# A change to a kernel

A Trainium2 kernel in raw Bass. Each change is traced through the code before it is run; then its result is given, and at the end why.

## The inputs

From the reference program:

~~~python
kernel_name = 'mk_decoder_postln_d1_seqx_r4_8a495b'
~~~

The reference program's inputs, by name, type and shape:

~~~text
x: float32 [4, 512, 256]
ctx_1024: float32 [4, 1601, 256]
L0_attn_in_proj_w: float32 [768, 256]
L0_attn_in_proj_b: float32 [768]
L0_attn_out_proj_w: float32 [256, 512]
L0_attn_out_proj_b: float32 [256]
L0_attn_dyn_w: float32 [240, 256]
L0_attn_dyn_b: float32 [240]
L0_xattn_w_q: float32 [256, 1024]
L0_xattn_w_kv: float32 [256, 2048]
L0_xattn_w_out: float32 [1024, 256]
L0_xattn_b_out: float32 [256]
L0_ffn_Wg: float32 [256, 8]
L0_ffn_W1: float32 [8, 256, 512]
L0_ffn_b1: float32 [8, 512]
L0_ffn_W2: float32 [8, 512, 256]
L0_ffn_b2: float32 [8, 256]
~~~

## The kernel

This version passes the check below. Parts that the changes do not touch are left out, as marked.

~~~python
from contextlib import ExitStack
import concourse.bass as bass
from concourse import mybir
P = 128
F32 = mybir.dt.float32
F32R = mybir.dt.float32r
U32 = mybir.dt.uint32
ALU = mybir.AluOpType
ACT = mybir.ActivationFunctionType
AX = mybir.AxisListType
B, N, E = 4, 512, 256
EC = E // P
NC = N // P
M = 1601
SH_, SD = 16, 16
TAPS, PAD_L = 15, 7
XH, XD = 16, 64
# ... lines 18 to 23 left out
NE, HID, TOPK = 8, 512, 2
HC = HID // P
QKV = 3 * E
DYN = SH_ * TAPS
ALLW = QKV + DYN
HALF = ALLW // 2
EPS = 1e-5
def sems(ctx, nc, names):
    return {n: ctx.enter_context(nc.semaphore(n)) for n in names.split()}
def need(eng, sem, value):
    if not isinstance(value, int) or value > 0:
        eng.wait_ge(sem, value)
def self_attention(nc, a, X, consts, loads, first, x1_hi, x1_lo):
    ident, ones, neghalf = consts["ident"], consts["ones"], consts["neghalf"]
    with ExitStack() as ctx:
        def sb(name, shape, dt=F32):
            return ctx.enter_context(nc.sbuf_tensor("sa_" + name, shape, dt))
# ... lines 41 to 45 left out
        bias = sb("bias", [P, ALLW])
# ... lines 47 to 52 left out
        w_hi = sb("w_hi", [P, EC, ALLW], F32R)
        w_lo = sb("w_lo", [P, EC, ALLW], F32R)
# ... lines 55 to 71 left out
        st = sb("st", [P, B, 6])
        mv = sb("mv", [P, B, 2])
        rstd = sb("rstd", [P, B])
        x1s_hi = sb("x1s_hi", [P, 2, EC, P], F32R)
        x1s_lo = sb("x1s_lo", [P, 2, EC, P], F32R)
        shift = sb("shift", [P, B])
# ... lines 78 to 92 left out
        block = ctx.enter_context(nc.Block())
# ... lines 94 to 159 left out
                nc.gpsimd.tensor_scalar(rstd[:], mv[:, :, 1], EPS, None, ALU.add).then_inc(s["rstd_half"], 1)
                pool.wait_ge(s["rstd_half"], c + 1)
                nc.gpsimd.tensor_tensor(rstd[:], rstd[:], neghalf[:, 0:B], ALU.pow).then_inc(s["rstd_done"], 1)
                nc.gpsimd.tensor_scalar(shift[:], mv[:, :, 0], -1.0, None, ALU.mult).then_inc(s["shift_half"], 1)
# ... lines 164 to 195 left out
        def _(pe):
# ... lines 197 to 275 left out
            steps = dict(P=(project, 1), C=(turn_cat, -1), O=(project_out, -1), X=(turn_x1, -2), K=(first_key, -1),
                         L=(first_key, -2))
# ... lines 278 to 281 left out
        def _(act):
# ... lines 283 to 318 left out
            def normalise(c):
                act.wait_ge(s["shift_done"], c + 1)
                for t in range(B):
                    nc.scalar.activation(X[:, t * NC + c], y[:, t], ACT.Identity, bias=shift[:, t:t + 1], scale=rstd[:, t:t + 1])\
                        .then_inc(s["x1_done"], 1)
            firsts = ((first.wa_hi[:], loads.wa_raw[:], "wa_in"), (first.ctx_hi[:, 0], loads.ctx_raw[:, 0], "ctx_in"),
                      (first.ctx_hi[:, 1], loads.ctx_raw[:, 1], "ctx_in"), (first.wb_hi[:], loads.wb_raw[:], "wb_in"))
            def split_first(c, j):
                if c < NC - 1:
                    return
                hi, raw, arrived = firsts[j]
# ... lines 330 to 355 left out
            steps = dict(P=(take, 1), C=(high_cat, -1), X=(high_x1, -2), T=(exp_taps, 0), E=(exp_scores, 0), S=(split_x, 2),
                         Q=(give_queries, 1), N=(normalise, -1), D=(split_first, 0), K=(high_key, -1), L=(high_key, -2))
            run(steps, "C0 X0 L1 C1 T P0 E X1 L2 C2 P1 D0 X2 L3 C3 S P2 D1 X3 P3 D2 Q K0 N D3")
        @block.vector
        def _(dve):
            done = [0]
            def link(ins):
                done[0] += 1
                ins.then_inc(s["step"], 1)
                dve.wait_ge(s["step"], done[0])
# ... lines 366 to 396 left out
            def tap_maxima(c):
                dve.wait_ge(s["qkv_ready"], 2 * B * (c + 1))
                logits = qkv[:, c % 2, :, QKV:ALLW].rearrange("p t (h k) -> p t h k", k=TAPS)
# ... lines 400 to 456 left out
            def statistics(c):
                for t in range(B):
                    ins = nc.vector.bn_aggr(mv[:, t], st[:, t])
                ins.then_inc(s["var_ready"], 1)
# ... lines 461 to 467 left out
            def low_key(c, j):
# ... lines 469 to 473 left out
                nc.vector.tensor_tensor(first.k_lo[:, cols], ps_qkv[:, j % 2, skip:CW], first.k_hi[:, cols].bitcast(F32),
                                        ALU.subtract).then_inc(s["key_lo"], 1)
            steps = dict(W=(split_out, 0), A=(attend, 0), M=(tap_maxima, 1), C=(low_cat, -1), R=(residual, -1),
                         V=(statistics, -1), X=(low_x1, -2), K=(low_key, -1), L=(low_key, -2))
# ... lines 478 to 484 stand in the diff
VALUES_FIRST = 5
def pexp_buffer(t):
    return NPB - 1 if t == MT - 1 else t % (NPB - 1)
def maxima_of(p):
    return [[("MX", p, c, h, q) for h in range(2)] for c in range(4) for q in range(NC)]
def first_keys(p):
    return [("K", p, 0), ("Q", p), ("K", p, 1)]
def first_round():
    steps = [("LDC",), ("LDA",), ("LDB",), ("X1",)] + [("V", t) for t in range(VALUES_FIRST)] + [("Q", 0)]
# ... lines 494 to 499 left out
def block(p, more, maxima, tail):
    steps = []
    def some(k):
        for _ in range(k):
            if maxima:
                steps.extend(maxima.pop(0))
    for t in range(MT):
        some(MX_BEFORE[t])
        steps.append(("S", p, t))
        some(MX_BEHIND[t])
        before, behind = more.get(t, ((), ()))
        steps.extend(before)
        if t % 2 == 1 and t >= 3:
            steps += [("PV", p, t - 3), ("PV", p, t - 2)]
        steps.extend(behind)
    some(len(maxima))
    steps += [("PV", p, t) for t in range(MT - 3, MT)]
    return steps + tail
def chain(p, back, at=3):
    return {at: ([("RS", p)], []), at + 1: ([], [("R1", p, 0)]), at + 2: ([], [("R1", p, 1)]), at + 3: ([], [("R1", p, 2)]),
            at + 4: ([], [("R1", p, 3), ("R2", p)]), at + 5: ([], [("R3", p), ("R4", p)]),
            at + 6: ([], [("OP", p, 0, back), ("OP", p, 1, back)])}
def join(*parts):
    out = {}
    for part in parts:
        for t, (before, behind) in part.items():
            b, e = out.get(t, ((), ()))
            out[t] = (list(b) + list(before), list(e) + list(behind))
    return out
def one_round(first=False, batch_ends=False, last=False):
    own = {1: ([], [("K", 1, 2), ("K", 1, 3)])}
    loads = {0: ([], ([] if last else [("LDB",)]) + [("LDA",)]), 10: ([], [("WA",)])}
# ... lines 532 to 542 stand in the diff
    return steps + block(1, join(nxt, values, chain(0, 0)), maxima_of(0), tail)
class Count:
    def __init__(self, before, steps, prev):
        self.before, self.here, self.prev, self.jobs, self.njobs = before, {}, prev, {}, 0
        self.prologue = not prev
        self.total = {}
        for st in steps:
            for k in self.keys(st, None):
                self.total[k] = self.total.get(k, 0) + 1
# ... lines 552 to 557 left out
        if st[0] in RING_JOBS:
# ... lines 559 to 563 left out
    def of(self, key):
        return self.before.get(key, 0) + self.here.get(key, 0)
    def slot(self):
        return self.njobs % RING
    def job(self, st):
        if st in self.jobs:
            slot, n = self.jobs[st]
            return slot, self.before.get("ring%d" % slot, 0) + n
        slot, n = self.prev[st]
        return slot, self.before.get("ring%d" % slot, 0) + n
# ... lines 574 to 584 left out
        for st in steps:
# ... lines 586 to 606 left out
class FirstLoads:
    def __init__(self, nc, ctx):
        self.ctx_raw, self.wa_raw, self.wb_raw = (
            ctx.enter_context(nc.sbuf_tensor(n, shape, F32))
            for n, shape in (("ctx_raw", [P, EC, M]), ("wa_raw", [P, WA_W]), ("wb_raw", [P, WB_W])))
        self.xbo = ctx.enter_context(nc.sbuf_tensor("xbo", [P, E], F32))
        self.sems = sems(ctx, nc, "ctx_in wa_in wb_in xbo_in")
    def start(self, sp, a):
# ... lines 615 to 617 left out
        sp.dma_start(self.wa_raw[:], a["pack_a"][QUADS - 1]).then_inc(self.sems["wa_in"], 16)
        sp.dma_start(self.wb_raw[:], a["pack_b"][QUADS - 1]).then_inc(self.sems["wb_in"], 16)
class FirstOperands:
    def __init__(self, nc, ctx, prefix):
        def sb(name, shape):
            return ctx.enter_context(nc.sbuf_tensor(prefix + name, shape, F32R))
        self.ctx_hi, self.ctx_lo = sb("ctx_hi", [P, EC, M]), sb("ctx_lo", [P, EC, M])
        self.wa_hi, self.wa_lo = sb("wa_hi", [P, WA_W]), sb("wa_lo", [P, WA_W])
# ... lines 626 to 640 stand in the diff
    def start(self, sp, a):
        sp.dma_start(self.wg[:], a["Wg"].rearrange("(k p) e -> p k e", p=P)).then_inc(self.sems["small_in"], 16)
        sp.dma_start(self.b1c[:], a["pack_e"][:, :, WW:].rearrange("e p c -> p e c")).then_inc(self.sems["small_in"], 16)
        for e in range(STG):
            self.load(sp, a, e)
def cross_attention(nc, a, X, consts, loads, first, ahead, x1_hi, x1_lo):
    ctx_raw, wa_raw, wb_raw = loads.ctx_raw, loads.wa_raw, loads.wb_raw
    ident, ones = consts["ident"], consts["ones"]
    with ExitStack() as ctx:
        def sb(name, shape, dt=F32):
            return ctx.enter_context(nc.sbuf_tensor("xa_" + name, shape, dt))
# ... lines 652 to 661 left out
        total = [sb(f"total{p}", [P, 2, N]) for p in range(2)]
        parts = sb("parts", [P, 2, NC, 4])
        negmax = sb("negmax", [P, NC, P])
        pv_sb, sums, inv, att = (sb(x, [P, N]) for x in ("pv_sb", "sums", "inv", "att"))
        att_hi, att_lo = sb("att_hi", [P, N], F32R), sb("att_lo", [P, N], F32R)
        ps_s = ctx.enter_context(nc.psum_tensor("ps_s", [P, 2, 2, N], F32))
# ... lines 668 to 677 stand in the diff
        def w_a(t, part, k):
            at = (k * P, EC * P + k * P, 2 * EC * P + k * 2 * P)[part]
            return t[:, at:at + (2 * P if part == 2 else P)]
# ... lines 681 to 684 left out
        def w_out(t, p):
            at = EC * 4 * P + p * E
# ... lines 687 to 700 left out
        def _(sp):
            def handle(i, n, st):
# ... lines 703 to 717 left out
                elif kind == "X1":
                    if not n.prologue:
                        slot, c = n.job(("K", 1, 3))
                        sp.wait_ge(filled[slot], c)
                    for dst, src in ((xh, x1_hi), (xl, x1_lo)):
                        sp.dma_start(dst[:].bitcast(F32), src[bass.ds(next_batch(i), 1)]
# ... lines 724 to 729 stand in the diff
            def take_bank(n):
                r = n.slot()
                need(pe, drained[r], n.of("ring%d" % r))
                return r
# ... lines 734 to 737 left out
            def handle(i, n, st):
# ... lines 739 to 752 left out
                elif kind == "PV":
# ... lines 754 to 761 left out
                    for h in range(2):
                        at = (2 * p + h) * XD
# ... lines 764 to 786 left out
                elif kind == "MX":
                    p, c, h, q = st[1:]
                    r = take_bank(n)
                    if not n.prologue:
                        kr, kc = n.job(("K", p, c))
                        pe.wait_ge(drained[kr], kc)
                    if c == 0:
                        qr, qc = n.job(("Q", p))
                        pe.wait_ge(drained[qr], qc)
                    nc.tensor.matmul(ps_ring[:, r, 0:CW], q_hi[p][half(h), q * P:(q + 1) * P],
                                     k_hi[p][half(h), KC0[c]:KC0[c] + CW], start=True, stop=True)\
# ... lines 798 to 804 stand in the diff
                    ins.then_inc(filled[r], 1)
                elif kind == "V":
                    t = st[1]
                    r = take_bank(n)
                    m, ms = rows(t), slice(t * P, t * P + rows(t))
# ... lines 810 to 812 left out
                elif kind == "RS":
# ... lines 814 to 816 left out
                    for h in range(2):
                        ins = nc.tensor.matmul(ps_ring[half(h), r, :], ones[:, 0:XD], total[p][:, h, :],
                                               start=True, stop=True)
                    ins.then_inc(filled[r], 1)
# ... lines 821 to 832 stand in the diff
            pe.wait_ge(s["ones_set"], 1)
            walk(pe, handle)
        @block.scalar
        def _(act):
            def handle(i, n, st):
# ... lines 838 to 851 left out
                elif kind == "K":
                    p, c = st[1:]
                    r = n.slot()
                    act.wait_ge(filled[r], n.of("ring%d" % r) + 1)
                    skip = 3 * CW - KC0[3] if c == 3 else 0
                    nc.scalar.copy(k_hi[p][:, KC0[c] + skip:KC0[c] + CW], ps_ring[:, r, skip:CW])\
                        .then_inc(s["k_hi_done"], 1)
                elif kind == "Q":
                    p = st[1]
# ... lines 861 to 867 stand in the diff
                    nc.scalar.copy(sums[:], ps_ring[:, r, :]).then_inc(drained[r], 1)
                elif kind == "R3":
                    act.wait_ge(s["att_done"], n.of("R3") + 1)
                    nc.scalar.copy(att_hi[:], att[:]).then_inc(s["att_hi_done"], 1)
                elif kind == "SH":
# ... lines 873 to 895 left out
        def add(eng, engine, n, st):
# ... lines 897 to 905 left out
        def _(pool):
            def handle(i, n, st):
                kind = st[0]
                if kind == "PV" and st[2] >= 1:
                    if not adds_on_vector(i, st[1]):
                        add(pool, nc.gpsimd, n, st)
                elif kind == "V" and st[1] == 0 and n.prologue:
                    pool.wait_ge(s["xbo_in"], 16)
                    for b in range(B):
# ... lines 915 to 920 stand in the diff
                    nc.gpsimd.tensor_tensor(ctx_lo[:, k], ctx_raw[:, k], ctx_hi[:, k].bitcast(F32), ALU.subtract)\
                        .then_inc(s["ctx_lo_done"], 1)
                elif kind == "WA":
                    pool.wait_ge(s["wa_hi_done"], n.of("WA") + 1)
                    nc.gpsimd.tensor_tensor(wa_lo[:], wa_raw[:], wa_hi[:].bitcast(F32), ALU.subtract)\
# ... lines 926 to 932 left out
        def _(dve):
# ... lines 934 to 940 left out
            def handle(i, n, st):
# ... lines 942 to 962 left out
                elif kind == "MX":
                    p, c, h, q = st[1:]
                    r = n.slot()
                    dve.wait_ge(filled[r], n.of("ring%d" % r) + 1)
                    nc.vector.tensor_reduce(parts[:, h, q, c:c + 1], ps_ring[:, r, 0:CW], AX.X, ALU.max)\
                        .then_inc(drained[r], 1)
                elif kind == "SH":
                    p = st[1]
                    r, c = n.job(("MX", p, 3, 1, NC - 1))
# ... lines 972 to 978 stand in the diff
                        dve.wait_ge(drained[r], c)
                        need(dve, s["att_done"], n.of("R2"))
                    cs = slice(st[2] * N // 4, (st[2] + 1) * N // 4)
                    nc.vector.reciprocal(inv[:, cs], sums[:, cs]).then_inc(s["inv_ready"], 1)
                elif kind == "R2":
                    dve.wait_ge(s["inv_ready"], n.of("R1"))
                    dve.wait_ge(s["pv_copied"], n.of("R2") + 1)
                    need(dve, s["att_ready"], n.of("R4"))
                    nc.vector.tensor_tensor(att[:], pv_sb[:], inv[:], ALU.mult).then_inc(s["att_done"], 1)
# ... lines 988 to 991 left out
                elif kind == "OP":
                    p, j, back = st[1:]
# ... lines 994 to 998 left out
                    nc.vector.tensor_tensor(xs, ps_ring[:, r, :], xs, ALU.add).then_inc(drained[r], 1)
            walk(dve, handle)
ASG = TOPK * B * NC
NBK = B * N * TOPK // P + NE - 1
YROWS = TOPK * B * N + NBK * P
def experts(nc, a, X, consts, ahead, out):
# ... lines 1005 to 1021 stand in the diff
        with ExitStack() as short:
            def tmp(name, shape, dt=F32):
                return short.enter_context(nc.sbuf_tensor("ex_" + name, shape, dt))
            probs = tmp("probs", [P, T, NE])
            gred = tmp("gred", [P, T])
# ... lines 1027 to 1038 left out
            place = tmp("place", [P, T, NE])
# ... lines 1040 to 1051 left out
            with ExitStack() as gate_only:
                xT_f = gate_only.enter_context(nc.sbuf_tensor("ex_xT_f", [P, 2, EC, P], F32))
                b1_row = gate_only.enter_context(nc.sbuf_tensor("ex_b1_row", [NE, HID], F32))
            val_q = tmp("val_q", [P, ASG, 2, NBK], BF16)
        xg = sb("xg", [P, 3, E])
# ... lines 1057 to 1081 stand in the diff
        block = ctx.enter_context(nc.Block())
        def tiles(b):
            return slice(NC * b, NC * (b + 1))
        @block.sync
        def _(sp):
            sp.dma_start(b2_all[:].rearrange("p e n -> p (e n)"),
                         a["b2"].rearrange("(o e) n -> o (e n)", o=1).broadcast_to([P, NE * E])).then_inc(s["b2_in"], 16)
            sp.wait_ge(s["b1_turned"], 1)
            sp.dma_start(ahead.b1_rows.rearrange("o (e n) -> (o e) n", e=NE), b1_row[:]).then_inc(s["b1_out"], 16)
# ... lines 1091 to 1101 stand in the diff
                sp.wait_ge(s_out[r], 16 * ((NBK - r + 2) // 3))
            for b in range(B):
                for j in range(TOPK):
                    src = ybuf[j * B * N + b * N:j * B * N + (b + 1) * N].rearrange("(t p) e -> p t e", p=P)
                    sp.dma_start(back[:, j * T + NC * b:j * T + NC * (b + 1), :], src).then_inc(back_in[b], 16)
# ... lines 1107 to 1111 left out
        def _(pool):
# ... lines 1113 to 1115 left out
            nc.gpsimd.iota(col[:], pattern=[[0, 1]], base=1, channel_multiplier=1, allow_small_or_imprecise_dtypes=True)
            nc.gpsimd.iota(spare[:], pattern=[[P, NBK]], base=TOPK * B * N + 1, channel_multiplier=1,
                           allow_small_or_imprecise_dtypes=True)
            nc.gpsimd.iota(steps16[:], pattern=[[0, NE], [P, T]], base=0, channel_multiplier=0,
# ... lines 1120 to 1126 stand in the diff
                pool.wait_ge(s["rstd_half"], b + 1)
                nc.gpsimd.tensor_tensor(rstd[:, tiles(b)], rstd[:, tiles(b)], neghalf[:, 0:NC], ALU.pow)\
                    .then_inc(s["rstd_ready"], 1)
                nc.gpsimd.tensor_scalar(shift[:, tiles(b)], mv[:, tiles(b), 0], -1.0, None, ALU.mult)\
                    .then_inc(s["shift_half"], 1)
                pool.wait_ge(s["rstd_ready"], b + 1)
                pool.wait_ge(s["shift_half"], b + 1)
                nc.gpsimd.tensor_tensor(shift[:, tiles(b)], shift[:, tiles(b)], rstd[:, tiles(b)], ALU.mult)\
                    .then_inc(s["shift_ready"], 1)
            def low_weights(e):
# ... lines 1137 to 1143 stand in the diff
                    pool.wait_ge(s["xb_tr"], q - 2)
                nc.gpsimd.indirect_dma_start(xg[:, q % 3, :], None, x2,
                                             bass.IndirectOffsetOnAxis(ap=gidx[:, q:q + 1], axis=0))\
                    .then_inc(g_in[q % 3], 16)
# ... lines 1148 to 1151 left out
            pool.wait_ge(s["x2_out"], 16 * B)
            pool.wait_ge(s["list_ready"], 1)
            for q in range(3):
                gather(q)
            for q in range(NBK):
                if q + 3 < NBK:
# ... lines 1158 to 1165 stand in the diff
                    pool.wait_ge(s["first_scaled"], t + 1)
                    nc.gpsimd.tensor_tensor(X[:, t], X[:, t], back[:, t], ALU.add).then_inc(s["first_added"], 1)
            add_first(0)
# ... lines 1169 to 1183 left out
        @block.tensor
        def _(pe):
            pe.wait_ge(ahead.sems["small_in"], 32)
            for c in range(HC):
# ... lines 1188 to 1205 stand in the diff
            pe.wait_ge(s["mask_ready"], 1)
            nc.tensor.matmul(ps_h[:, 0, 0:T * NE], ones[:], mask[:].rearrange("p t e -> p (t e)"), start=True, stop=True)\
                .then_inc(s["rank_mm"], 1)
            nc.tensor.matmul(ps_h[:, 1, 0:T * NE], below[:], mask[:].rearrange("p t e -> p (t e)"), start=True, stop=True)\
                .then_inc(s["rank_mm"], 1)
# ... lines 1211 to 1245 left out
            def second_layer(q):
# ... lines 1247 to 1250 left out
                for n, (h, w, c) in enumerate(terms):
                    if n == 2 * HC:
                        pe.wait_ge(s["h_done"], q + 1)
                    at = EC * HID + c * E
# ... lines 1255 to 1269 left out
        def _(act):
            def take_weights(e):
                act.wait_ge(raw_in[e % STG], 16 * (e // STG + 1))
                nc.scalar.copy(w_hi[:, e], w_raw[e % STG][:]).then_inc(s["w_hi_done"], 1)
            def normalise(b, ready, sem):
                act.wait_ge(ready, b + 1)
                for t in range(NC * b, NC * (b + 1)):
                    nc.scalar.activation(X[:, t], X[:, t], ACT.Identity, bias=shift[:, t:t + 1], scale=rstd[:, t:t + 1])\
# ... lines 1278 to 1299 stand in the diff
                nc.scalar.copy(xb_hi[:], ps_x[:, q % 2, 0:E]).then_inc(s["xb_hi_done"], 1)
            def high_h(q):
                act.wait_ge(s["h_tr"], q + 1)
                need(act, s["y_mm"], q)
                nc.scalar.activation(h_hi[:], ps_t[:, q % 2], ACT.Relu).then_inc(s["h_hi_done"], 1)
            act.wait_ge(s["list_ready"], 1)
            take_x(0)
            for q in range(NBK):
# ... lines 1308 to 1315 stand in the diff
                    nc.scalar.mul(back[:, t], back[:, t], norm[:, t, 0:1]).then_inc(s["first_scaled"], 1)
            scale_first(0)
            scale_first(1)
# ... lines 1319 to 1323 left out
        def _(dve):
            done = [0]
            def link(ins):
                done[0] += 1
                ins.then_inc(s["step"], 1)
                dve.wait_ge(s["step"], done[0])
            def statistics(t0, sem):
                for t in range(t0, t0 + NC):
                    ins = nc.vector.bn_stats(st_[:, t], X[:, t])
                link(ins)
                for t in range(t0, t0 + NC):
                    ins = nc.vector.bn_aggr(mv[:, t], st_[:, t])
# ... lines 1336 to 1357 stand in the diff
            link(nc.vector.tensor_tensor(probs[:], probs[:], over_experts(gred[:]), ALU.mult))
            for t in range(T):
                ins = nc.vector.max(top[:, t], probs[:, t])
# ... lines 1361 to 1370 left out
            nc.vector.tensor_tensor(mask[:], hot[:, 0], hot[:, 1], ALU.add).then_inc(s["mask_ready"], 1)
# ... lines 1372 to 1397 left out
            link(nc.vector.tensor_reduce(pos[:], picked[:].rearrange("p j t e -> p (j t) e"), AX.X, ALU.add))
            ROUND = 12582912.0
            link(nc.vector.tensor_scalar(quo[:], pos[:], -63.5, 1.0 / P, ALU.add, ALU.mult))
            link(nc.vector.tensor_scalar(quo[:], quo[:], ROUND, ROUND, ALU.add, ALU.subtract))
            link(nc.vector.scalar_tensor_tensor(out=rem[:], in0=quo[:], scalar=-float(P), in1=pos[:],
                                                op0=ALU.mult, op1=ALU.add))
            link(nc.vector.tensor_tensor(one_q[:], iota[:, 0:NBK].unsqueeze(1).broadcast_to([P, ASG, NBK]),
                                         quo[:].unsqueeze(2).broadcast_to([P, ASG, NBK]), ALU.is_equal))
            nc.vector.tensor_scalar(val_q[:, :, 0], one_q[:], col[:], None, ALU.mult).then_inc(s["val_done"], 1)
            nc.vector.tensor_tensor(val_q[:, :, 1], one_q[:], iota_a[:].unsqueeze(2).broadcast_to([P, ASG, NBK]), ALU.mult)\
                .then_inc(s["val_done"], 1)
            for n in range(0, ASG, 8):
                if n >= 16:
                    dve.wait_ge(s["table_step"], n // 8 - 1)
# ... lines 1412 to 1472 left out
            for b in range(B):
# ... lines 1474 to 1478 left out
                statistics(NC * b, s["fvar"])
def build(nc, a, out):
    with ExitStack() as ctx:
        X = ctx.enter_context(nc.sbuf_tensor("X", [P, B * NC, E], F32))
# ... lines 1483 to 1494 stand in the diff
    import numpy as np
    f = {k: np.asarray(v) for k, v in i.items()}
    q, k = f["L0_xattn_w_q"], f["L0_xattn_w_kv"][:, :XH * XD]
# ... lines 1498 to 1536 left out
~~~

## The check

Each version is built for the chip and then run in the instruction-level simulator with its race detector on. The run must end, and the outputs must be finite and agree with the reference within bounds. A version can fail by a data race, a semaphore race, a deadlock, NaN or inf, wrong values, a read of memory that it has not written, or a refusal by the build. The simulator fills memory that was never written with NaN and refuses most reads of bytes that still belong to an earlier tile.

## Change 1, to the kernel above

~~~diff
--- before.py
+++ after.py
@@ -478,7 +478,7 @@
             tap_maxima(0)
             run(steps, "A0 X0 L1 C0 C1 A2 A1 X1 L2 R0 C2 A3 W X2 L3 R1 C3 X3 R2 A4 R3 V A5 M K0")
 RING = 3
-RING_JOBS = ("K", "Q", "MX", "SH", "V", "RS", "OP")
+RING_JOBS = ("K", "Q", "MX", "SH", "V", "RS", "OP", "TX", "GT")
 NPB = 7
 MX_BEFORE = (0, 0, 1, 0, 0, 0, 0, 0, 0, 0, 1, 0, 1)
 MX_BEHIND = (1, 1, 1, 1, 1, 1, 1, 1, 1, 1, 1, 1, 1)
@@ -532,11 +532,17 @@
     if batch_ends:
         loads = join(loads, {0: ([], [("LDC",)]), 2: ([], [("X1",)]), 5: ([], [("CX", 0)]), 8: ([], [("CX", 1)])})
     tail = [("SH", 1)] + ([] if last else first_keys(0))
+    if last:
+        loads = join(loads, {0: ([], [("ST", 0)]), 3: ([], [("ST", 1)]), 11: ([], [("ST", 2)])})
     steps = block(0, join(own, loads, {} if first else chain(1, 1)), maxima_of(1), tail)
     if last:
-        end = [("RS", 1)] + [("R1", 1, k) for k in range(4)] + [("R2", 1), ("R3", 1), ("R4", 1),
-                                                               ("OP", 1, 0, 0), ("OP", 1, 1, 0)]
-        return steps + block(1, chain(0, 0, at=5), [], end)
+        end = [("RS", 1), ("FR", 0), ("FM", 0), ("FH", 0), ("FR", 1), ("FL", 0), ("FM", 1), ("FH", 1), ("OP", 1, 0, 0),
+               ("FL", 1), ("OP", 1, 1, 0)]
+        head = {t: ([], [("NM", NC * t + k) for k in range(NC)]) for t in range(B - 1)}
+        head = join(head, {3: ([], [("TX", 0), ("WX", 0)]), 5: ([], [("GT", 0), ("TX", 1)]),
+                           6: ([], [("WX", 1)]), 7: ([], [("GT", 1), ("TX", 2), ("TX", 3)]),
+                           9: ([], [("GT", 2), ("GT", 3), ("TX", 4), ("TX", 5)]), 11: ([], [("GT", 4), ("GT", 5)])})
+        return steps + block(1, join(chain(0, 0, at=5), head), [], end)
     nxt = {1: ([], [("K", 0, 2), ("K", 0, 3)]), 6: ([], [("WB",)])}
     values = {t: ([], [("V", t - 3), ("V", t - 2)]) for t in range(3, MT, 2)}
     tail = [("SH", 0)] + [("V", t) for t in range(MT - 3, MT)] + first_keys(1)
@@ -626,15 +632,23 @@
         self.wb_hi, self.wb_lo = sb("wb_hi", [P, WB_W]), sb("wb_lo", [P, WB_W])
         self.k_hi, self.k_lo = sb("k_hi0", [P, M]), sb("k_lo0", [P, M])
 STG = 2
+EARLY = 2
+DONE = (B - 1) * NC
 WW = EC * HID + HC * E
 class Ahead:
-    def __init__(self, nc, ctx):
+    def __init__(self, nc, ctx, w_all):
         def sb(name, shape):
             return ctx.enter_context(nc.sbuf_tensor("ex_" + name, shape, F32, side="right"))
+        T = B * NC
+        self.w_all = w_all
+        self.x2 = nc.dram_tensor("x2", [B * N, E], F32, kind="Internal").ap()
+        self.st, self.mv, self.rstd, self.shift = sb("st", [P, T, 6]), sb("mv", [P, T, 2]), sb("rstd", [P, T]), sb("shift", [P, T])
+        self.logits = sb("logits", [P, T, NE])
         self.raw = [sb(f"raw{u}", [P, WW]) for u in range(STG)]
         self.b1c, self.wg = sb("b1c", [P, NE, HC]), sb("wg", [P, EC, NE])
         self.b1_rows = nc.dram_tensor("b1_rows", [1, NE * HID], F32, kind="Internal").ap()
-        self.sems = sems(ctx, nc, "raw_in0 raw_in1 small_in")
+        self.sems = sems(ctx, nc, "raw_in0 raw_in1 small_in w_hi_done w_lo_half lo_pool var_ready rstd_half rstd_ready shift_half "
+                                  "shift_ready x_done x2_out")
         self.raw_in = [self.sems[f"raw_in{u}"] for u in range(STG)]
     def load(self, sp, a, e):
         sp.dma_start(self.raw[e % STG][:], a["pack_e"][e][:, 0:WW]).then_inc(self.raw_in[e % STG], 16)
@@ -668,10 +682,13 @@
         ps_pv = ctx.enter_context(nc.psum_tensor("ps_pv", [P, N], F32))
         ps_ring = ctx.enter_context(nc.psum_tensor("ps_ring", [P, RING, 512], F32))
         s = sems(ctx, nc, "ones_set zero_set scores_ready exp_done pv_done add_done pv_copied att_ready "
-                          "k_hi_done q_hi_done shift_ready x1_in ctx_hi_done ctx_lo_done "
+                          "k_hi_done q_hi_done maxima_in x1_in ctx_hi_done ctx_lo_done "
                           "wa_hi_done wa_lo_done wb_hi_done wb_lo_done att_done att_hi_done bias_added filled0 filled1 filled2 "
                           "drained0 drained1 drained2 inv_ready")
         s.update(loads.sems)
+        s.update(sems(ctx, nc, "fin_inv fin_att fin_hi fin_lo stats_done"))
+        ah = ahead.sems
+        xT_g = [negmax[:].rearrange("p c n -> p (c n)"), total[0][:, 0, :]]
         filled = [s[f"filled{r}"] for r in range(RING)]
         drained = [s[f"drained{r}"] for r in range(RING)]
         block = ctx.enter_context(nc.Block())
@@ -724,6 +741,14 @@
                                      .rearrange("b p k n -> p (b k) n")).then_inc(s["x1_in"], 16)
                     if n.prologue:
                         ahead.start(sp, a)
+                elif kind == "NM" and st[1] % NC == NC - 1:
+                    t = st[1] + 1
+                    sp.wait_ge(ah["x_done"], t)
+                    sp.dma_start(ahead.x2.rearrange("(t p) e -> p t e", p=P)[:, t - NC:t, :], X[:, t - NC:t, :])\
+                        .then_inc(ah["x2_out"], 16)
+                elif kind == "WX":
+                    sp.wait_ge(ah["lo_pool"], st[1] + 1)
+                    ahead.load(sp, a, st[1] + STG)
             walk(sp, handle)
         @block.tensor
         def _(pe):
@@ -798,7 +823,7 @@
                         .then_inc(filled[r], 1)
                 elif kind == "SH":
                     r = take_bank(n)
-                    pe.wait_ge(s["shift_ready"], 2 * (n.of("SH") + 1))
+                    pe.wait_ge(s["maxima_in"], 2 * (n.of("SH") + 1))
                     for q in range(NC):
                         ins = nc.tensor.matmul(ps_ring[:, r, q * P:(q + 1) * P], negmax[:, q, :], ident[:],
                                                start=True, stop=True)
@@ -821,12 +846,36 @@
                 elif kind == "OP":
                     p, j = st[1:3]
                     r = take_bank(n)
-                    pe.wait_ge(s["att_ready"], n.of("R4"))
+                    if n.of("FL"):
+                        pe.wait_ge(s["fin_lo"], j + 1)
+                    else:
+                        pe.wait_ge(s["att_ready"], n.of("R4"))
                     for q in range(2):
                         cs = slice((2 * j + q) * P, (2 * j + q + 1) * P)
                         terms = [(att_hi[:, cs], w_out(wa_hi, p)), (att_lo[:, cs], w_out(wa_hi, p)),
                                  (att_hi[:, cs], w_out(wa_lo, p))]
                         ins = project(ps_ring[:, r, q * E:(q + 1) * E], terms)
+                    ins.then_inc(filled[r], 1)
+                elif kind == "TX":
+                    u = st[1]
+                    r = take_bank(n)
+                    pe.wait_ge(ah["x_done"], 2 * u + 2)
+                    for j in range(2):
+                        for k in range(EC):
+                            ins = nc.tensor.transpose(ps_ring[:, r, (EC * j + k) * P:(EC * j + k + 1) * P],
+                                                      X[:, 2 * u + j, k * P:(k + 1) * P], ident[:])
+                    ins.then_inc(filled[r], 1)
+                elif kind == "GT":
+                    u = st[1]
+                    r = take_bank(n)
+                    if u == 0:
+                        pe.wait_ge(ah["small_in"], 32)
+                    tr, tc = n.job(("TX", u))
+                    pe.wait_ge(drained[tr], tc)
+                    for j in range(2):
+                        for k in range(EC):
+                            ins = nc.tensor.matmul(ps_ring[:, r, j * NE:(j + 1) * NE], xT_g[u % 2][:, (EC * j + k) * P:(EC * j + k + 1) * P],
+                                                   ahead.wg[:, k], start=k == 0, stop=k == EC - 1)
                     ins.then_inc(filled[r], 1)
             def t_of(n):
                 return n.here.get("S", 0) % 2
@@ -861,7 +910,25 @@
                     r = n.slot()
                     act.wait_ge(filled[r], n.of("ring%d" % r) + 1)
                     nc.scalar.copy(q_hi[p][:], ps_ring[:, r, :]).then_inc(s["q_hi_done"], 1)
-                elif kind == "RS":
+                elif kind == "NM":
+                    t = st[1]
+                    if t == 0:
+                        act.wait_ge(ah["shift_ready"], B - 1)
+                    nc.scalar.activation(X[:, t], X[:, t], ACT.Identity, bias=ahead.shift[:, t:t + 1], scale=ahead.rstd[:, t:t + 1])\
+                        .then_inc(ah["x_done"], 1)
+                elif kind == "TX":
+                    u = st[1]
+                    r = n.slot()
+                    act.wait_ge(filled[r], n.of("ring%d" % r) + 1)
+                    if u >= 2:
+                        gr, gc = n.job(("GT", u - 2))
+                        act.wait_ge(filled[gr], gc)
+                    nc.scalar.copy(xT_g[u % 2], ps_ring[:, r, :]).then_inc(drained[r], 1)
+                elif kind == "FH":
+                    cs = slice(st[1] * N // 2, (st[1] + 1) * N // 2)
+                    act.wait_ge(s["fin_att"], st[1] + 1)
+                    nc.scalar.copy(att_hi[:, cs], att[:, cs]).then_inc(s["fin_hi"], 1)
+                elif kind == "RS" and n.here.get("RS", 0) < 2:
                     r = n.slot()
                     act.wait_ge(filled[r], n.of("ring%d" % r) + 1)
                     need(act, s["inv_ready"], n.of("R1"))
@@ -915,6 +982,29 @@
                         ins = nc.gpsimd.tensor_tensor(X[:, b * NC:(b + 1) * NC], X[:, b * NC:(b + 1) * NC],
                                                       loads.xbo[:].unsqueeze(1).broadcast_to([P, NC, E]), ALU.add)
                     ins.then_inc(s["bias_added"], 1)
+                elif kind == "ST" and st[1] == B - 2:
+                    ts = slice(0, DONE)
+                    pool.wait_ge(ah["var_ready"], B - 1)
+                    nc.gpsimd.tensor_scalar(ahead.rstd[:, ts], ahead.mv[:, ts, 1], EPS, None, ALU.add).then_inc(ah["rstd_half"], B - 1)
+                    pool.wait_ge(ah["rstd_half"], B - 1)
+                    nc.gpsimd.tensor_tensor(ahead.rstd[:, ts], ahead.rstd[:, ts], consts["neghalf"][:, ts], ALU.pow)\
+                        .then_inc(ah["rstd_ready"], B - 1)
+                    nc.gpsimd.tensor_scalar(ahead.shift[:, ts], ahead.mv[:, ts, 0], -1.0, None, ALU.mult)\
+                        .then_inc(ah["shift_half"], B - 1)
+                    pool.wait_ge(ah["rstd_ready"], B - 1)
+                    pool.wait_ge(ah["shift_half"], B - 1)
+                    nc.gpsimd.tensor_tensor(ahead.shift[:, ts], ahead.shift[:, ts], ahead.rstd[:, ts], ALU.mult)\
+                        .then_inc(ah["shift_ready"], B - 1)
+                elif kind == "WX":
+                    x = st[1]
+                    pool.wait_ge(ahead.raw_in[x % STG], 16)
+                    nc.gpsimd.tensor_copy(ahead.w_all[:, x, 0], ahead.raw[x % STG][:]).then_inc(ah["w_hi_done"], 1)
+                    pool.wait_ge(ah["w_hi_done"], x + 1)
+                    for k in range(2):
+                        cs = slice(k * WW // 2, (k + 1) * WW // 2)
+                        nc.gpsimd.tensor_tensor(ahead.w_all[:, x, 1, cs], ahead.raw[x % STG][:, cs],
+                                                ahead.w_all[:, x, 0, cs].bitcast(F32), ALU.subtract)\
+                            .then_inc(ah["lo_pool" if k else "w_lo_half"], 1)
                 elif kind == "CX" and st[1] == 0:
                     k = st[1]
                     pool.wait_ge(s["ctx_hi_done"], n.of("CX") + 1)
@@ -972,7 +1062,47 @@
                     dve.wait_ge(drained[r], c)
                     for h, col in ((0, 0), (1, XD)):
                         nc.vector.tensor_reduce(negmax[:, :, col:col + 1], parts[:, h], AX.X, ALU.max, negate=True)\
-                            .then_inc(s["shift_ready"], 1)
+                            .then_inc(s["maxima_in"], 1)
+                elif kind == "ST":
+                    b = st[1]
+                    if b == 0:
+                        r, c = n.job(("OP", 0, 1, 0))
+                        dve.wait_ge(drained[r], c)
+                    for t in range(NC * b, NC * (b + 1)):
+                        ins = nc.vector.bn_stats(ahead.st[:, t], X[:, t])
+                    ins.then_inc(s["stats_done"], 1)
+                    dve.wait_ge(s["stats_done"], b + 1)
+                    for t in range(NC * b, NC * (b + 1)):
+                        ins = nc.vector.bn_aggr(ahead.mv[:, t], ahead.st[:, t])
+                    ins.then_inc(ah["var_ready"], 1)
+                elif kind == "GT":
+                    u = st[1]
+                    r = n.slot()
+                    dve.wait_ge(filled[r], n.of("ring%d" % r) + 1)
+                    nc.vector.tensor_copy(ahead.logits[:, 2 * u:2 * u + 2].rearrange("p t e -> p (t e)"), ps_ring[:, r, 0:2 * NE])\
+                        .then_inc(drained[r], 1)
+                elif kind == "FR":
+                    cs = slice(st[1] * N // 2, (st[1] + 1) * N // 2)
+                    r, c = n.job(("RS", 1))
+                    if st[1] == 0:
+                        dve.wait_ge(filled[r], c)
+                        need(dve, s["att_done"], n.of("R2"))
+                    nc.vector.reciprocal(inv[:, cs], ps_ring[:, r, cs]).then_inc(drained[r] if st[1] else s["fin_inv"], 1)
+                elif kind == "FM":
+                    cs = slice(st[1] * N // 2, (st[1] + 1) * N // 2)
+                    if st[1] == 0:
+                        dve.wait_ge(s["fin_inv"], 1)
+                    else:
+                        r, c = n.job(("RS", 1))
+                        dve.wait_ge(drained[r], c)
+                    dve.wait_ge(s["pv_copied"], n.of("COPY"))
+                    need(dve, s["att_ready"], n.of("R4"))
+                    nc.vector.tensor_tensor(att[:, cs], pv_sb[:, cs], inv[:, cs], ALU.mult).then_inc(s["fin_att"], 1)
+                elif kind == "FL":
+                    cs = slice(st[1] * N // 2, (st[1] + 1) * N // 2)
+                    dve.wait_ge(s["fin_hi"], st[1] + 1)
+                    nc.vector.tensor_tensor(att_lo[:, cs], att[:, cs], att_hi[:, cs].bitcast(F32), ALU.subtract)\
+                        .then_inc(s["fin_lo"], 1)
                 elif kind == "R1":
                     if st[2] == 0:
                         r, c = n.job(("RS", st[1]))
@@ -1005,17 +1135,17 @@
     ident, ones, neghalf = consts["ident"], consts["ones"], consts["neghalf"]
     T = B * NC
     BF16 = mybir.dt.bfloat16
-    x2 = nc.dram_tensor("x2", [B * N, E], F32, kind="Internal").ap()
+    x2 = ahead.x2
     ybuf = nc.dram_tensor("ybuf", [YROWS, E], F32, kind="Internal").ap()
     with ExitStack() as ctx:
         def sb(name, shape, dt=F32):
             return ctx.enter_context(nc.sbuf_tensor("ex_" + name, shape, dt))
-        w_hi = sb("w_hi", [P, NE, WW], F32R)
-        w_lo = sb("w_lo", [P, NE, WW], F32R)
+        sb("w_room", [P, NE, 2, WW], F32R)
+        w_all = ahead.w_all
+        w_hi, w_lo = w_all[:, :, 0], w_all[:, :, 1]
         wg, b1c, w_raw, raw_in = ahead.wg, ahead.b1c, ahead.raw, ahead.raw_in
         b1_all, b2_all = sb("b1_all", [P, NE, HID]), sb("b2_all", [P, NE, E])
-        st_, mv, rstd = sb("st", [P, T, 6]), sb("mv", [P, T, 2]), sb("rstd", [P, T])
-        shift = sb("shift", [P, T])
+        st_, mv, rstd, shift, logits = ahead.st, ahead.mv, ahead.rstd, ahead.shift, ahead.logits
         norm = sb("norm", [P, T, TOPK])
         gidx, sidx = sb("gidx", [P, NBK], U32), sb("sidx", [P, NBK], U32)
         eidi = sb("eidi", [P, NBK], U32)
@@ -1057,25 +1187,22 @@
         xb_hi, xb_lo = sb("xb_hi", [P, E], F32R), sb("xb_lo", [P, E], F32R)
         h_f, h_hi, h_lo = sb("h_f", [P, HID]), sb("h_hi", [P, HID], F32R), sb("h_lo", [P, HID], F32R)
         y_sb = sb("y_sb", [P, 3, E])
-        back = w_hi[:, 0:4, :].bitcast(F32).rearrange("p a (b e) -> p (a b) e", e=E)
+        back = w_all[:, 0:2].bitcast(F32).rearrange("p a s (b e) -> p (a s b) e", e=E)
         ps_x = ctx.enter_context(nc.psum_tensor("ps_x", [P, 2, 512], F32))
         ps_h = ctx.enter_context(nc.psum_tensor("ps_h", [P, 2, HID], F32))
         ps_t = ctx.enter_context(nc.psum_tensor("ps_t", [P, 2, HID], F32))
         ps_y = ctx.enter_context(nc.psum_tensor("ps_y", [P, 2, 512], F32))
-        s = sems(ctx, nc, "w_hi_done lo_pool lo_dve var_ready rstd_half rstd_ready shift_half shift_ready x_done x2_out xT_tr "
-                          "xT_act xT_dve gate_mm gate_sub gate_exp b1_tr b1_turned b1_out b1_in b2_in consts_done mask_ready rank_mm "
+        s = sems(ctx, nc, "lo_dve xT_tr logits_in "
+                          "xT_act gate_mm gate_sub gate_exp b1_tr b1_turned b1_out b1_in b2_in consts_done mask_ready rank_mm "
                           "digits_ready one_q_done one_r_done val_done table_step list_ready step "
                           "g_in0 g_in1 g_in2 s_out0 s_out1 s_out2 xb_tr xb_hi_done xb_done "
                           "h_mm h_copied h_tr h_hi_done h_done y_mm y_copied back_in0 back_in1 back_in2 back_in3 first_added "
                           "first_scaled fvar frstd_half frstd fshift_half fshift fdone stored")
-        BY_POOL, BY_DVE = (0, 1, 2, 5, 6, 7), (3, 4)
-        ACT_TILES = NC * 2
+        BY_POOL, BY_DVE = (0, 1, 2, 3, 6, 7), (4, 5)
+        s.update(ahead.sems)
         def lo_done(eng, experts_done):
             need(eng, s["lo_pool"], sum(e < experts_done for e in BY_POOL))
             need(eng, s["lo_dve"], sum(e < experts_done for e in BY_DVE))
-        def xT_done(eng, tiles_done):
-            need(eng, s["xT_act"], min(tiles_done, ACT_TILES))
-            need(eng, s["xT_dve"], tiles_done - ACT_TILES)
         g_in = [s["g_in0"], s["g_in1"], s["g_in2"]]
         s_out = [s["s_out0"], s["s_out1"], s["s_out2"]]
         back_in = [s[f"back_in{b}"] for b in range(B)]
@@ -1091,11 +1218,10 @@
             sp.wait_ge(s["b1_out"], 16)
             sp.dma_start(b1_all[:].rearrange("p e n -> p (e n)"), ahead.b1_rows.broadcast_to([P, NE * HID]))\
                 .then_inc(s["b1_in"], 16)
-            for b in range(B):
-                sp.wait_ge(s["x_done"], NC * (b + 1))
-                sp.dma_start(x2.rearrange("(t p) e -> p t e", p=P)[:, tiles(b), :], X[:, tiles(b), :])\
-                    .then_inc(s["x2_out"], 16)
-            for e in range(STG, NE):
+            sp.wait_ge(s["x_done"], T)
+            sp.dma_start(x2.rearrange("(t p) e -> p t e", p=P)[:, tiles(B - 1), :], X[:, tiles(B - 1), :])\
+                .then_inc(s["x2_out"], 16)
+            for e in range(STG + EARLY, NE):
                 lo_done(sp, e - STG + 1)
                 ahead.load(sp, a, e)
             for r in range(3):
@@ -1120,7 +1246,7 @@
                            allow_small_or_imprecise_dtypes=True)
             nc.gpsimd.affine_select(out=below[:], in_=ones[:], compare_op=ALU.is_gt, fill=0.0, base=0,
                                     pattern=[[1, P]], channel_multiplier=-1).then_inc(s["consts_done"], 1)
-            for b in range(B):
+            for b in range(B - 1, B):
                 pool.wait_ge(s["var_ready"], b + 1)
                 nc.gpsimd.tensor_scalar(rstd[:, tiles(b)], mv[:, tiles(b), 1], EPS, None, ALU.add)\
                     .then_inc(s["rstd_half"], 1)
@@ -1137,7 +1263,7 @@
                 pool.wait_ge(s["w_hi_done"], e + 1)
                 nc.gpsimd.tensor_tensor(w_lo[:, e], w_raw[e % STG][:], w_hi[:, e].bitcast(F32), ALU.subtract)\
                     .then_inc(s["lo_pool"], 1)
-            for e in BY_POOL[:3]:
+            for e in BY_POOL[EARLY:4]:
                 low_weights(e)
             def gather(q):
                 if q >= 3:
@@ -1158,8 +1284,8 @@
                     gather(q + 3)
                 if q >= 1:
                     scatter(q - 1)
-                if q in (1, 2, 4):
-                    low_weights(BY_POOL[{1: 3, 2: 4, 4: 5}[q]])
+                if q in (1, 3):
+                    low_weights(BY_POOL[{1: 4, 3: 5}[q]])
             scatter(NBK - 1)
             def add_first(b):
                 for t in range(NC * b, NC * (b + 1)):
@@ -1188,18 +1314,18 @@
                 ins = nc.tensor.transpose(ps_y[0:NE, 1, c * P:(c + 1) * P], b1c[:, :, c], ident[:])
             ins.then_inc(s["b1_tr"], 1)
             def gate(t):
-                xT_done(pe, t + 1)
+                pe.wait_ge(s["xT_act"], t - DONE + 1)
                 for k in range(EC):
-                    ins = nc.tensor.matmul(ps_t[:, 0, t * NE:(t + 1) * NE], xT_f[:, t % 2, k], wg[:, k],
+                    ins = nc.tensor.matmul(ps_t[:, 0, (t - DONE) * NE:(t - DONE + 1) * NE], xT_f[:, t % 2, k], wg[:, k],
                                            start=k == 0, stop=k == EC - 1)
                 ins.then_inc(s["gate_mm"], 1)
-            for t in range(T):
+            for t in range(DONE, T):
                 pe.wait_ge(s["x_done"], t + 1)
-                xT_done(pe, t - 1)
+                need(pe, s["xT_act"], t - DONE - 1)
                 for k in range(EC):
                     ins = nc.tensor.transpose(ps_x[:, t % 2, k * P:(k + 1) * P], X[:, t, k * P:(k + 1) * P], ident[:])
                 ins.then_inc(s["xT_tr"], 1)
-                if t >= 1:
+                if t > DONE:
                     gate(t - 1)
             gate(T - 1)
             pe.wait_ge(s["consts_done"], 1)
@@ -1278,22 +1404,17 @@
                         .then_inc(sem, 1)
             def take_turned(b):
                 for t in range(NC * b, NC * (b + 1)):
-                    act.wait_ge(s["xT_tr"], t + 1)
-                    need(act, s["gate_mm"], t - 1)
+                    act.wait_ge(s["xT_tr"], t - DONE + 1)
+                    need(act, s["gate_mm"], t - DONE - 1)
                     nc.scalar.copy(xT_f[:, t % 2].rearrange("p k n -> p (k n)"), ps_x[:, t % 2, 0:E]).then_inc(s["xT_act"], 1)
-            take_weights(0)
-            normalise(0, s["shift_ready"], s["x_done"])
-            normalise(1, s["shift_ready"], s["x_done"])
-            take_turned(0)
-            normalise(2, s["shift_ready"], s["x_done"])
-            take_turned(1)
-            normalise(3, s["shift_ready"], s["x_done"])
-            take_weights(1)
             take_weights(2)
+            normalise(B - 1, s["shift_ready"], s["x_done"])
+            take_turned(B - 1)
+            take_weights(3)
             act.wait_ge(s["gate_sub"], 1)
             nc.scalar.activation(probs[:], probs[:], ACT.Exp).then_inc(s["gate_exp"], 1)
-            take_weights(3)
             take_weights(4)
+            take_weights(5)
             def take_x(q):
                 act.wait_ge(s["xb_tr"], q + 1)
                 need(act, s["h_mm"], q)
@@ -1308,8 +1429,8 @@
                 if q + 1 < NBK:
                     take_x(q + 1)
                 high_h(q)
-                if q in (1, 2, 4):
-                    take_weights({1: 5, 2: 6, 4: 7}[q])
+                if q in (1, 3):
+                    take_weights({1: 6, 3: 7}[q])
             def scale_first(b):
                 act.wait_ge(back_in[b], 16 * TOPK)
                 for t in range(NC * b, NC * (b + 1)):
@@ -1336,22 +1457,17 @@
                 ins.then_inc(sem, 1)
             def over_experts(x):
                 return x.unsqueeze(2).broadcast_to([P, T, NE])
-            for b in range(B):
-                statistics(NC * b, s["var_ready"])
+            statistics(DONE, s["var_ready"])
             dve.wait_ge(s["b1_tr"], 1)
             nc.vector.tensor_copy(b1_row[:], ps_y[0:NE, 1, :]).then_inc(s["b1_turned"], 1)
-            for t in range(ACT_TILES, T):
-                dve.wait_ge(s["xT_tr"], t + 1)
-                need(dve, s["gate_mm"], t - 1)
-                nc.vector.tensor_copy(xT_f[:, t % 2].rearrange("p k n -> p (k n)"), ps_x[:, t % 2, 0:E]).then_inc(s["xT_dve"], 1)
             def low_weights(e):
                 dve.wait_ge(s["w_hi_done"], e + 1)
                 nc.vector.tensor_tensor(w_lo[:, e], w_raw[e % STG][:], w_hi[:, e].bitcast(F32), ALU.subtract)\
                     .then_inc(s["lo_dve"], 1)
-            dve.wait_ge(s["gate_mm"], T)
-            logits = ps_t[:, 0, 0:T * NE].rearrange("p (t e) -> p t e", e=NE)
-            link(nc.vector.tensor_reduce(gred[:], logits, AX.X, ALU.max))
-            nc.vector.tensor_tensor(probs[:], logits, over_experts(gred[:]), ALU.subtract).then_inc(s["gate_sub"], 1)
+            dve.wait_ge(s["gate_mm"], NC)
+            link(nc.vector.tensor_copy(logits[:, DONE:T].rearrange("p t e -> p (t e)"), ps_t[:, 0, 0:NC * NE]))
+            link(nc.vector.tensor_reduce(gred[:], logits[:], AX.X, ALU.max))
+            nc.vector.tensor_tensor(probs[:], logits[:], over_experts(gred[:]), ALU.subtract).then_inc(s["gate_sub"], 1)
             dve.wait_ge(s["gate_exp"], 1)
             link(nc.vector.tensor_reduce(gred[:], probs[:], AX.X, ALU.add))
             link(nc.vector.reciprocal(gred[:], gred[:]))
@@ -1483,12 +1599,14 @@
         consts = {n: ctx.enter_context(nc.sbuf_tensor(n, [P, P], F32)) for n in ("ident", "ones", "neghalf")}
         x1_hi = nc.dram_tensor("x1_hi", [B, P, EC, N], F32, kind="Internal").ap()
         x1_lo = nc.dram_tensor("x1_lo", [B, P, EC, N], F32, kind="Internal").ap()
+        with ExitStack() as place:
+            w_all = place.enter_context(nc.sbuf_tensor("ex_w", [P, NE, 2, WW], F32R))
         with ExitStack() as early:
             loads = FirstLoads(nc, early)
             with ExitStack() as place:
                 first = FirstOperands(nc, place, "first_")
             self_attention(nc, a, X, consts, loads, first, x1_hi, x1_lo)
-            ahead = Ahead(nc, ctx)
+            ahead = Ahead(nc, ctx, w_all)
             cross_attention(nc, a, X, consts, loads, first, ahead, x1_hi, x1_lo)
         experts(nc, a, X, consts, ahead, out)
 def layout(i):
~~~

### Trace

1. Hunks in order.
- RING_JOBS gains TX and GT.
- The last round gains ST, NM, TX, GT and WX, and an FR/FM/FH/FL tail.
- Ahead gains w_all, x2, st, mv, rstd, shift, logits and semaphores.
- Cross attention renames shift_ready to maxima_in and views xT_g over negmax and total[0].
- SP, PE, Act, Pool and DVE get handlers.
- Experts takes w_hi and w_lo from w_all, handles only tiles 12..15, and moves the splits (BY_POOL, BY_DVE).
- Build places w_all at the base of the early region.

2. Aliasing of w_all. WW = 2*512 + 4*256 = 2048, so one expert's hi and lo take 16384 B. WX 0 writes bytes 0..16383 and WX 1 writes 16384..32767. The loads lie there: ctx_raw 12808 B, wa_raw (from `at = EC * 4 * P + p * E`, 1536 columns) 6144 B, then wb_raw and xbo. After them comes first.ctx_hi. wa_hi starts past 18952 + wb + 1024 + 25616, beyond 32768, so OP's weights are untouched.

3. Does anyone still read those bytes? In the last round K(1,2) and K(1,3) run at t=1 of block 0, no V is scheduled, and first_keys is dropped by `[] if last`. WA at t=10 of block 0 reads wa_raw. Pool waits wa_hi_done and then reads wa_raw itself, and WX comes behind Pool's wait on its own later rstd_half, which covers that read. PE's ctx_hi reads were followed by ring jobs that DVE waited for. Pool's `pool.wait_ge(ah["var_ready"], B - 1)` at t=11 follows all of DVE's earlier work. WX is in block 1 at t=3 and t=6, so the overlay is ordered.

4. ST. Each batch has four quads, since XH=16 heads go four to a round, so batches 0..2 ended rounds earlier. The late OP(1,·,1) at t=9 writes batch 3. Even if it wrote batch 2, the six MX jobs before ST 2 revisit every slot of RING = 3, and each wait on filled follows PE's wait on drained. bn_stats to bn_aggr is closed by `dve.wait_ge(s["stats_done"], b + 1)` with values 1, 2, 3.

5. Pool statistics. The increments are B-1 = 3, waited as 3. Is `then_inc(..., B - 1)` legal? The Trainium skill's overview lists compute semaphores as incrementing by 1, and the printed compute increments before were all 1. Nothing printed shows the builder enforcing this, so it remains an open risk. In experts, b=3 waits var_ready 4 = 3+1, rstd_half 4, rstd_ready 4, shift_half 4 and shift_ready 4. All can be met, each by a single producer after the previous block.

6. NM. Act waits shift_ready 3, then normalises 12 tiles. SP ships four at x_done 4, 8, 12. The experts block adds four for 16, and x2_out reaches 48+16 = 64 = 16*B. Once NM has run, no engine in cross attention needs old batches' X as it was before NM.

7. TX and GT buffers.
- TX 0 writes negmax. Its last reader is SH 1 on PE, and TX 0's filled count comes after it. PE's matmuls complete in program order by the Trainium skill's tensor engine page.
- TX 1 writes total[0][:,0] at t=5 behind; RS 0 is "before" at t=5, so it precedes on PE. The adds of block 1 concern p=1.
- TX 2 waits filled of GT 0 (t=5), TX 3 that of GT 1 (t=7), TX 4 and 5 those of GT 2 and 3 (t=9). Each GT stands earlier in the list, and GT u waits drained of TX u. No cycle forms, since every wait points backwards in one common list.

8. Shapes. TX fills 4*128 = 512 fp32, one bank. GT writes 8 columns twice; the second start clears bits only, after group j=0 has ended. DVE copies 16 columns into logits[:, 2u:2u+2]. Six GT give tiles 0..11. Each job drains once.

9. Tail.
- The third RS has here count 2, so Act skips it if the count advances after the handler; walk's lines are left out. Ordinary rounds hold two RS, so they keep the Act path.
- FR 0 waits filled and writes inv 0:256; FR 1 writes the rest and increments drained. FM 0 waits fin_inv, FM 1 waits drained.
- `n.of("COPY")` needs a key in left-out lines; two blocks per round would match the old R2+1.
- FH waits fin_att, FL waits fin_hi. OP j waits fin_lo j+1 and reads columns 256j..256j+255. Earlier OPs see FL = 0 and keep att_ready.
- att_hi reuse: OP(0,1,0) at t=11 was consumed by DVE before FM, so PE has finished reading it.

10. WX counts. Pool waits raw_in 16, copies hi, waits w_hi_done x+1, and subtracts in halves of 1024 columns; the second half raises lo_pool. SP then reloads raw[x], giving raw_in 32. Take_weights(2) and (3) wait 32. SP's reload sees both reads finished, as Pool's second half completes on all cores after the first.

11. Expert splits. BY_POOL[2:4] = 2, 3. SP load 4 waits lo_pool 3, load 5 waits 4, load 6 adds lo_dve 1, load 7 lo_dve 2. Act takes 2, 3, 4, 5, then 6 at q=1 and 7 at q=3; Pool does 6 and 7 at the same q. Take 5 needs load 5, which needs lo_pool 4, raised before Pool's list_ready wait. DVE's calls for 4 and 5 stand in left-out lines, as does PE's weight wait; every expert becomes available no later than before.

12. Gate in experts. For t=12..15 xT_tr, xT_act and gate_mm count 1..4. The transpose of t=14 waits xT_act 1, Act for t=14 waits gate_mm 1, and DVE waits gate_mm 4. The removed xT_dve has no remaining printed user. The DVE copy to logits is linked before the reduce reads it.

13. back: w_all[:, 0:2] gives 2*2*8 = 32 tiles of 256, matching T*TOPK. It is filled after the s_out waits. w_room holds the same 128 KiB from the same base, because early is closed. Space: the right side grows by 384+128+64+64+512 = 1152 B during cross attention; the total cannot be formed from the printed lines.

14. Weighing. No race, cycle or unwritten read follows from the printed lines. The riskiest new access is WX's write over ctx_raw, wa_raw and ctx_hi, closed by the var_ready wait at t=11 and Pool's own wait on rstd_half. The residual doubts are the increment of 3, the room for 1152 B and the left-out calls. The forecast is that the version passes.

Verdict before the run: it passes the check (chance of passing: 72 in 100).

### Result

The version failed with a data race.

~~~text
RaceCondition: Single-core race (core 0)
WRITE(ex_val_q) without proper synchronization with prior op READ(ex_b1_row) that updates b1_out to 16, but this WRITE only waited on b1_out >= 0. The prior op is SDMA packets on HWDGE queue of SP (qSPDynamicHW) engines 0,1,2,3,4,5,6,7 (#105 on engine 0).
Prior Instruction I-12068 :  SP DMACopy wait:S[b1_turned]>=1 out=[dt.float32@b1_rows_set:[[512, 8], [1, 512]]] in=[dt.float32@ex_b1_row_set:[[512, 8], [1, 512]]] queue=qSPDynamicHW mode=Copy oob_is_err=True cce_op=AluOpType.bypass single_packet=False ant_dge_precooked=True  update:S[b1_out]+=16
Current Instruction I-17446 : DVE TensorScalarPtr wait:S[step]>=31 out=[dt.bfloat16@ex_val_q_set:[[2496, 128], [78, 32], [1, 39]]] in=[dt.bfloat16@ex_one_q_set:[[1248, 128], [1, 1248]], dt.float32@ex_col_set:[[1, 128], [1, 1]]] op0=AluOpType.mult reverse0=False op1=AluOpType.bypass reverse1=False apply_transpose=False is_tensor_scalar_addr=False is_scalar_tensor_tensor=False is_tensor_tensor_scan=False negate_second_output=False  update:S[val_done]++1
~~~

## Trying a fix

The DVE write of `val_q` reuses bytes of `b1_row`, because `gate_only` is closed before `val_q` is allocated. SP's DMA #105 still reads them; it raises `b1_out` to 16, but DVE's known value is 0. `step` >= 31 only orders DVE's own work. Before the change SP waited for `b1_out` before it issued load 2, Act's `take_weights(2)` waited for that load, and Act raised `gate_exp` afterwards, which DVE awaits. The line `for e in range(STG + EARLY, NE):` starts SP's loads at 4, with 2 and 3 moved to `WX`, and `take_weights(4)` stands behind `gate_exp`. The chain is gone. With `val_q` kept on `b1_row`'s bytes, a repair must order `val_q`'s first write after `b1_out` 16; a wait there keeps the early loads. `xT_f` remains covered by `gate_mm`.

~~~diff
--- before.py
+++ after.py
@@ -1520,4 +1520,5 @@
             link(nc.vector.tensor_tensor(one_q[:], iota[:, 0:NBK].unsqueeze(1).broadcast_to([P, ASG, NBK]),
                                          quo[:].unsqueeze(2).broadcast_to([P, ASG, NBK]), ALU.is_equal))
+            dve.wait_ge(s["b1_out"], 16)
             nc.vector.tensor_scalar(val_q[:, :, 0], one_q[:], col[:], None, ALU.mult).then_inc(s["val_done"], 1)
             nc.vector.tensor_tensor(val_q[:, :, 1], one_q[:], iota_a[:].unsqueeze(2).broadcast_to([P, ASG, NBK]), ALU.mult)\
~~~

The count 16 is the DMA's full completion, and it has one producer, so DVE's two `val_q` writes follow the read. No cycle forms: DVE raised `b1_turned` much earlier, and SP issues the DMA on that alone. No space is added. What remains is a second ordering that the old load 2 wait supplied, perhaps for `b1_all` or `b2_all`, whose waits lie in left-out lines, or a fault in the moved expert splits. Both look less likely than a pass. Chance of passing: 85 in 100.

The patched version passed the check.

The run confirms that one wait on `b1_out` is enough in the simulator; the patched version was not run on a chip. It cures the fault: both writes of `val_q` now follow the completed DMA. All of the early work stays. Only the overlap of those writes, and of DVE's work behind them, with a late DMA is given up. Act could wait instead, ahead of the Exp that raises `gate_exp`. The forecast's worry about `b1_all`, `b2_all` and the expert splits was a guess at left-out lines, and no fault showed there.

## Why change 1 failed

The deciding rule is on the Trainium skill's DMA page: only the full 16 shows that all of a DMA's data has landed, and so that its source has been read. After the change no wait of DVE's reached that count, directly or through another engine. The old protection was indirect, through Act's place for `take_weights(2)`; nothing named `b1_row`. A chip has the same gap. If the DMA ran late, wrong bias bits would reach `b1_rows` and `b1_all`. This was not run on a chip.

The trace in hindsight. No step visited the overlay of `val_q` on `b1_row`. Step 13 checked `w_all`, `w_room` and `back`.

Step 11's counts for loads 4 to 7 are right, "load 5, which needs lo_pool 4" among them, but they test only for deadlock: it never asked what the old load 2 had proved to Act and DVE. Step 10 even noted "Take_weights(2) and (3) wait 32", now fed from cross attention, and did not carry that into the experts block. Step 11's claim that "every expert becomes available no later than before" was asserted without a count.

Three printed places pointed to the fault: `val_q = tmp(...)` just after the `gate_only` block, `range(STG + EARLY, NE)` below SP's `b1_out` wait, and `take_weights(4)` below the wait on `gate_sub` and the Exp.

Step 5's doubt about an increment of 3 did not materialise in the simulator: the patched version keeps those lines and passes. That pass says nothing about the chip. Step 14's "No race, cycle or unwritten read follows from the printed lines" was false as a clearance: the printed lines show the overlay and the lost chain. That no wait in DVE's left-out lines replaces the chain is known from the message. The step also named the wrong access as the riskiest.

To carry over. When a prefetch moves ahead of a wait on its issuing queue, list what its completion used to prove to other engines. Then check every buffer that reuses memory read or written by a DMA covered by that wait.
